# A change to a kernel

A Trainium2 kernel in raw Bass. Each change is traced through the code before it is run; then its result is given, and at the end why.

## The inputs

From the reference program:

~~~python
kernel_name = 'mk_seq_postln_d1_jaxref_r8_8a362b'
~~~

The reference program's inputs, by name, type and shape:

~~~text
L0_attn_x: float32 [16, 512, 128]
L0_attn_Wq: float32 [128, 128]
L0_attn_bq: float32 [128]
L0_attn_Wk: float32 [128, 128]
L0_attn_bk: float32 [128]
L0_attn_Wv: float32 [128, 128]
L0_attn_bv: float32 [128]
L0_attn_Wo: float32 [128, 128]
L0_attn_bo: float32 [128]
L0_attn_Wks: float32 [128]
L0_attn_bks: float32 []
L0_ffn_gate_w: float32 [8, 128]
L0_ffn_w1: float32 [8, 128, 128]
L0_ffn_w2: float32 [8, 128, 128]
L0_ffn_w3: float32 [8, 128, 128]
L0_ffn_w1s: float32 [1, 128, 128]
L0_ffn_w2s: float32 [1, 128, 128]
L0_ffn_w3s: float32 [1, 128, 128]
~~~

## The kernel

This version passes the check below. Parts that the changes do not touch are left out, as marked.

~~~python
from contextlib import ExitStack
import numpy as np
import concourse.bass as bass
from concourse import mybir
ALU = mybir.AluOpType
ACT = mybir.ActivationFunctionType
F32 = mybir.dt.float32
BF16 = mybir.dt.bfloat16
AX_X = mybir.AxisListType.X
P = 128
B, T, C = 16, 512, 128
HEADS = 16
HS = C // HEADS
KEEP = 64
QB = 64
NBLK = T // QB
NCAND = NBLK - 1
EXPERTS = 8
NE = EXPERTS + 1
HIDDEN = 128
TILES = T // P
SCALE = 1.0 / HS ** 0.5
EPS = 1e-5
MASKED = -1e30
KVS = 2 * C + 1
PAIRS = HEADS // 2
GRP = 4
SHARED = EXPERTS
ORDER = [SHARED] + list(range(EXPERTS))
CONST_PARTS = [("ident", P), ("seen", P), ("future", P), ("future0", P), ("before", P),
# ... lines 31 to 47 left out
def post_ln_layer(nc, x, x_t, wq_t, bq, w_kvs, b_kvs, wo_t, bo, gate_t, w1, w3, w2, consts, out):
    gate_dram = nc.dram_tensor("gate_dram", (2, EXPERTS, T), F32, kind="Internal").ap()
    with ExitStack() as ctx:
        def sb(name, shape, dt=F32):
            return ctx.enter_context(nc.sbuf_tensor(name, shape, dt))
        def bank(name):
            return ctx.enter_context(nc.psum_tensor(name, [P, 512], F32))
        def sem(name):
            return ctx.enter_context(nc.semaphore(name))
# ... lines 57 to 71 left out
        bias_all = sb("bias_all", [P, KVS])
        bias_new = sb("bias_new", [P, KVS])
        wo_sb = sb("wo_sb", [P, C])
        wo2 = sb("wo2", [P, 2, C])
        bo_sb = sb("bo_sb", [P, C])
        gate_w = sb("gate_w", [P, EXPERTS])
        w1_sb = sb("w1_sb", [P, NE, HIDDEN])
        w3_sb = sb("w3_sb", [P, NE, HIDDEN])
        w2_sb = sb("w2_sb", [P, NE, C])
        xt_sb = sb("xt_sb", [P, 2, T])
        xn_sb = sb("xn_sb", [P, 2, TILES, C])
        q_sb = sb("q_sb", [P, 2, T])
        qb_sb = sb("qb_sb", [P, 2, T], BF16)
        qbd = sb("qbd", [P, NBLK, HEADS, QB])
# ... lines 86 to 99 left out
        z1 = sb("z1", [P, TILES, C])
        stats = sb("stats", [P, TILES, 6])
        mv = sb("mv", [P, TILES, 2])
        rstd = sb("rstd", [P, TILES])
        eps = sb("eps", [P, TILES])
        var = sb("var", [P, TILES])
        var2 = sb("var2", [P, TILES])
        minus_half = sb("minus_half", [P, TILES])
        x1 = sb("x1", [P, 2, TILES, C])
        x1t = sb("x1t", [P, 2, T])
        lmax = sb("lmax", [P, TILES])
        lsub = sb("lsub", [P, TILES, EXPERTS])
        lexp = sb("lexp", [P, TILES, EXPERTS])
# ... lines 113 to 115 left out
        better = sb("better", [P, TILES, EXPERTS, EXPERTS])
        equal = sb("equal", [P, TILES, EXPERTS, EXPERTS])
        rank8 = sb("rank8", [P, TILES, EXPERTS])
        gate = sb("gate", [P, TILES, EXPERTS])
        gate_rows = sb("gate_rows", [EXPERTS, T])
        gate_b = sb("gate_b", [P, EXPERTS, T])
        xe = sb("xe", [P, 2, T])
        tanh_g = sb("tanh_g", [P, T])
        gated = sb("gated", [P, T])
        hid = sb("hid", [P, 2, T])
        z2 = sb("z2", [P, TILES, C])
        stats2 = sb("stats2", [P, TILES, 6])
        mv2 = sb("mv2", [P, TILES, 2])
        rstd2 = sb("rstd2", [P, TILES])
        y_sb = sb("y_sb", [P, 2, TILES, C])
        bank_a = bank("bank_a")
        bank_b = bank("bank_b")
        bank_kv = bank("bank_kv")
        bank_o = bank("bank_o")
        bank_m = bank("bank_m")
        bank_g = bank("bank_g")
        bank_u = bank("bank_u")
        bank_f = bank("bank_f")
        weights_in = sem("weights_in")
        xt_in = [sem("xt_in0"), sem("xt_in1")]
        xn_in = [sem("xn_in0"), sem("xn_in1")]
        qbd_in = [sem("qbd_in0"), sem("qbd_in1")]
        gate_out = sem("gate_out")
        gate_in = sem("gate_in")
        y_out = [sem("y_out0"), sem("y_out1")]
        tables_ready = sem("tables_ready")
        zeroed = sem("zeroed")
        half_set = sem("half_set")
        ones_zeroed = sem("ones_zeroed")
        q_done = sem("q_done")
        kv_done = sem("kv_done")
        tp_done = sem("tp_done")
        count_done = sem("count_done")
        a_done = sem("a_done")
# ... lines 155 to 157 left out
        x1t_done = sem("x1t_done")
        logit_done = sem("logit_done")
        gatet_done = sem("gatet_done")
        g_done = sem("g_done")
        u_done = sem("u_done")
# ... lines 163 to 165 left out
        kt_ready = sem("kt_ready")
        exp_done = sem("exp_done")
        x1t_ready = sem("x1t_ready")
        lexp_ready = sem("lexp_ready")
        gate_rows_ready = sem("gate_rows_ready")
        tanh_done = sem("tanh_done")
        kvs_ready = sem("kvs_ready")
        ties_done = sem("ties_done")
        beats_ready = sem("beats_ready")
        perm_ready = sem("perm_ready")
        mask_ready = sem("mask_ready")
        max_ready = sem("max_ready")
        weighted = sem("weighted")
# ... lines 179 to 181 left out
        stats_done = sem("stats_done")
        mv_ready = sem("mv_ready")
        x1_ready = sem("x1_ready")
        gate_step = sem("gate_step")
        lsub_ready = sem("lsub_ready")
        gate_ready = sem("gate_ready")
        xe_ready = sem("xe_ready")
        gated_done = sem("gated_done")
        hid_ready = sem("hid_ready")
        z2_ready = sem("z2_ready")
        stats2_done = sem("stats2_done")
        mv2_ready = sem("mv2_ready")
        waited = sem("waited")
        y_ready = sem("y_ready")
        res_ready = sem("res_ready")
        var_done = sem("var_done")
        rstd_ready = sem("rstd_ready")
        var2_done = sem("var2_done")
        rstd2_ready = sem("rstd2_ready")
        N_WEIGHTS = 12
        N_MASKED = 2 * NBLK
        PART = NBLK // 2
        QBD_DMAS = 2 * HEADS
        def wait(eng, s, count):
            if not (isinstance(count, int) and count <= 0):
                eng.wait_ge(s, count)
        class Seq:
            def __init__(self, n, half, d=0):
                self.n, self.half = n + (half + d) // 2, (half + d) % 2
                self.b = 2 * self.n + self.half
        LOOP_FROM, LOOP_TO = 2, B - 2
        def steps(eng, step):
            def peeled(b):
                step(b // 2, b % 2, lambda d: 0 <= b + d < B)
            for b in range(LOOP_FROM):
                peeled(b)
            with eng.Fori(0, (LOOP_TO - LOOP_FROM) // 2) as i:
                for half in range(2):
                    step(i + LOOP_FROM // 2, half, lambda d: True)
            for b in range(LOOP_TO, B + 2):
                peeled(b)
        block = ctx.enter_context(nc.Block())
        @block.sync
        def _(sp):
            loads = [(table[:], consts), (wq_sb[:], wq_t), (bq_sb[:], bq), (wkvs_sb[:], w_kvs),
                     (bias_all[:], b_kvs.to_broadcast([P, KVS])),
                     (bias_new[KEEP:P, :], b_kvs.to_broadcast([P - KEEP, KVS])),
                     (wo_sb[:], wo_t), (bo_sb[:], bo.to_broadcast([P, C])), (gate_w[:], gate_t),
                     (w1_sb[:], w1), (w3_sb[:], w3), (w2_sb[:], w2)]
            def load_xt(s):
                sp.dma_start(xt_sb[:, s.half, :], x_t[s.b]).then_inc(xt_in[s.half], 16)
            def load_xn(s):
                sp.dma_start(xn_sb[:, s.half, :, :],
                             x[s.b].rearrange("(t p) c -> p t c", p=P)).then_inc(xn_in[s.half], 16)
            def hold(s, count):
                wait(sp, s, count)
                sp.sem_inc(waited, 1)
            def spread_queries(s, part):
                blocks = slice(part * PART, (part + 1) * PART)
                for src, dst in ((q_sb, qbd), (qb_sb, qbd_bf)):
                    for h in range(HEADS):
                        rows = slice(h * HS, (h + 1) * HS)
                        sp.dma_start(dst[rows, blocks, h, :],
                                     src[rows, s.half, :].rearrange("p (k q) -> p k q", q=QB)[:, blocks, :]
                                     ).then_inc(qbd_in[part], 16)
            load_xt(Seq(0, 0))
            for dst, src in loads:
                sp.dma_start(dst, src).then_inc(weights_in, 16)
            load_xn(Seq(0, 0))
            sp.wait_ge(zeroed, 2)
            sp.wait_ge(q_ready, 1)
            spread_queries(Seq(0, 0), 0)
            def step(n, half, has):
                now, nxt, prev, prev2 = Seq(n, half), Seq(n, half, 1), Seq(n, half, -1), Seq(n, half, -2)
                if has(0):
                    hold(b_done, N_MASKED * now.b)
                    spread_queries(now, 1)
                if has(1):
                    hold(kv_done, NCAND * now.b)
                    load_xt(nxt)
                    hold(z1_ready, TILES * now.b)
                    load_xn(nxt)
                    hold(q_ready, nxt.b + 1)
                    hold(b_done, N_MASKED * now.b + NBLK)
                    spread_queries(nxt, 0)
                if has(-1):
                    hold(gate_rows_ready, prev.b + 1)
                    sp.dma_start(gate_dram[prev.half], gate_rows[:]).then_inc(gate_out, 16)
                    hold(gate_out, 16 * prev.b + 16)
                    hold(xe_ready, EXPERTS * prev.b)
                    sp.dma_start(gate_b[:].rearrange("p e t -> p (e t)"),
                                 gate_dram[prev.half].rearrange("e t -> (e t)").partition_broadcast(P)
                                 ).then_inc(gate_in, 16)
                if has(-2):
                    hold(y_ready, prev2.b + 1)
                    sp.dma_start(out[prev2.b].rearrange("(t p) c -> p t c", p=P),
                                 y_sb[:, prev2.half, :, :]).then_inc(y_out[prev2.half], 16)
            steps(sp, step)
            for half in range(2):
                sp.wait_ge(y_out[half], 16 * (B // 2))
        @block.gpsimd
        def _(pool):
            pool.memset(qbd[:], 0.0).then_inc(zeroed, 1)
            pool.memset(minus_half[:], -0.5).then_inc(half_set, 1)
            pool.memset(eps[:], EPS).then_inc(half_set, 1)
            pool.wait_ge(half_set, 2)
            pool.wait_ge(weights_in, 16 * N_WEIGHTS)
            def step(n, half, has):
                now, prev, prev2 = Seq(n, half), Seq(n, half, -1), Seq(n, half, -2)
                if has(0):
                    pool.wait_ge(xn_in[now.half], 16 * now.n + 16)
                    pool.tensor_tensor(xn_sb[:, now.half], xn_sb[:, now.half],
                                       bo_sb[:].unsqueeze(1).to_broadcast([P, TILES, C]),
                                       ALU.add).then_inc(res_ready, 1)
                if has(-1):
                    pool.wait_ge(mv_ready, prev.b + 1)
                    pool.tensor_tensor(var[:], mv[:, :, 1], eps[:], ALU.add).then_inc(var_done, 1)
                    pool.wait_ge(var_done, prev.b + 1)
                    pool.tensor_tensor(rstd[:], var[:], minus_half[:], ALU.pow).then_inc(rstd_ready, 1)
                if has(-2):
                    pool.wait_ge(mv2_ready, prev2.b + 1)
                    pool.tensor_tensor(var2[:], mv2[:, :, 1], eps[:], ALU.add).then_inc(var2_done, 1)
                    pool.wait_ge(var2_done, prev2.b + 1)
                    pool.tensor_tensor(rstd2[:], var2[:], minus_half[:], ALU.pow).then_inc(rstd2_ready, 1)
            steps(pool, step)
        @block.tensor
        def _(pe):
            def mm(out_, lhs, rhs, start=True, stop=True):
                return pe.matmul(out_, lhs, rhs, start=start, stop=stop, skip_group_check=True)
            m_reader = [None]
            def use_bank_m(reader, count_after):
                if m_reader[0]:
                    pe.wait_ge(*m_reader[0])
                m_reader[0] = (reader, count_after)
            def queries(s):
                pe.wait_ge(xt_in[s.half], 16 * s.n + 16)
                use_bank_m(q_ready, s.b + 1)
                mm(bank_m[:], wq_sb[:], xt_sb[:, s.half, :]).then_inc(q_done, 1)
            def project(s, c):
                wait(pe, mask_ready, NCAND * s.b + c - 1)
                if c == 1:
                    mm(bank_kv[:, 0:KVS], xt_sb[:, s.half, 0:P], wkvs_sb[:]).then_inc(kv_done, 1)
                    return
                mm(bank_kv[KEEP:P, 0:KVS], xt_sb[:, s.half, QB * c:QB * (c + 1)], wkvs_sb[:])
                pe.wait_ge(perm_ready, (NCAND - 1) * s.b + c - 1)
                mm(bank_kv[0:KEEP, 0:KVS], perm[:], kvs[:, c - 2, :]).then_inc(kv_done, 1)
            def turn(s, c):
                pe.wait_ge(kvs_ready, NCAND * s.b + c)
                pe.transpose(bank_kv[:, 3 * P:4 * P], kvs[:, c - 1, 2 * C:KVS].to_broadcast([P, P]), ident)
                use_bank_m(kt_ready, NCAND * s.b + c)
                pe.transpose(bank_m[:, 0:P], kvs[:, c - 1, 0:C], ident).then_inc(tp_done, 1)
            def count(s, c):
                pe.wait_ge(beats_ready, NCAND * s.b + c)
                mm(bank_kv[:, 3 * P:4 * P], seen_bf[:], beats[:], stop=False)
                mm(bank_kv[:, 3 * P:4 * P], ident_bf[:], future_bf[:], start=False).then_inc(count_done, 1)
            def logits_a(s, k, g):
                c = max(k, 1) - 1
# ... lines 339 to 352 left out
            def logits_b(s, k, g):
                c = max(k, 1) - 1
                wait(pe, exp_done, N_MASKED * s.b + 2 * k + g)
                mm(bank_b[:], kt[:, c, :], qbd[:, k, 8 * g:8 * g + 8, :].rearrange("p h q -> p (h q)"),
                   stop=False)
                mm(bank_b[:], mask[:, k, :], ident_bf[:].unsqueeze(1).to_broadcast([P, 4, P]),
                   start=False, stop=False)
                pe.wait_ge(max_ready, N_MASKED * s.b + 2 * k + g + 1)
                for p in range(4):
                    last = mm(bank_b[:, p * P:(p + 1) * P],
                              rowmax[:, k % 2, 4 * g + p:4 * g + p + 1].to_broadcast([P, P]),
                              negid_bf[:], start=False, stop=p == 3)
                last.then_inc(b_done, 1)
# ... lines 366 to 382 left out
            def project_out(s, j):
                pe.wait_ge(attn_ready, NBLK * s.b + 2 * j + 2)
                use_bank_m(z1_ready, TILES * s.b + j + 1)
                for h in range(2):
                    last = mm(bank_m[:, 0:C], attn[:, h].rearrange("p k q -> p (k q)"), wo2[:, h, :],
                              start=h == 0, stop=h == 1)
                last.then_inc(y_done, 1)
            def turn_x1(s):
                pe.wait_ge(x1_ready, s.b + 1)
                use_bank_m(x1t_ready, s.b + 1)
                for t in range(TILES):
                    last = pe.transpose(bank_m[:, t * P:(t + 1) * P], x1[:, s.half, t, :], ident)
                last.then_inc(x1t_done, 1)
            def gate_logits(s):
                pe.wait_ge(x1t_ready, s.b + 1)
                use_bank_m(lsub_ready, s.b + 1)
                for t in range(TILES):
                    last = mm(bank_m[:, EXPERTS * t:EXPERTS * (t + 1)], x1t[:, s.half, t * P:(t + 1) * P], gate_w[:])
                last.then_inc(logit_done, 1)
            def turn_gates(s):
                pe.wait_ge(gate_ready, s.b + 1)
                use_bank_m(gate_rows_ready, s.b + 1)
                for t in range(TILES):
                    last = pe.transpose(bank_m[0:EXPERTS, t * P:(t + 1) * P], gate[:, t, :], ident)
                last.then_inc(gatet_done, 1)
            def up(s, n):
                e = ORDER[n]
                wait(pe, hid_ready, NE * s.b + n)
                if n > 0:
                    pe.wait_ge(xe_ready, EXPERTS * s.b + n)
                src = x1t[:, s.half, :] if n == 0 else xe[:, n % 2, :]
                mm(bank_g[:], w1_sb[:, e, :], src).then_inc(g_done, 1)
                mm(bank_u[:], w3_sb[:, e, :], src).then_inc(u_done, 1)
            def down(s, n):
                e = ORDER[n]
                pe.wait_ge(hid_ready, NE * s.b + n + 1)
                if n == 0:
                    wait(pe, z2_ready, s.b)
                for t in range(TILES):
                    last = mm(bank_f[:, t * C:(t + 1) * C], hid[:, (s.half + n) % 2, t * P:(t + 1) * P], w2_sb[:, e, :],
                              start=n == 0 and t == 0, stop=n == NE - 1)
                if n == NE - 1:
                    last.then_inc(ffn_done, 1)
            pe.wait_ge(weights_in, 16 * N_WEIGHTS)
            pe.wait_ge(tables_ready, 1)
            queries(Seq(0, 0))
            project(Seq(0, 0), 1)
            turn(Seq(0, 0), 1)
            def step(n, half, has):
                now, nxt, prev, prev2 = Seq(n, half), Seq(n, half, 1), Seq(n, half, -1), Seq(n, half, -2)
                if has(0):
                    m_reader[0] = (kt_ready, NCAND * now.b + 1)
                for k in range(NBLK):
                    if has(0):
                        logits_a(now, k, 0)
                    if k < 6 and has(-2):
                        up(prev2, k + 2)
                    if k >= 6 and has(-1):
                        up(prev, k - 6)
                    if has(0):
                        logits_a(now, k, 1)
                    if k == 4 and has(-1):
                        turn_x1(prev)
                    if has(0) and k > 0:
                        logits_b(now, k - 1, 0)
                    if has(-1) and k == 0:
                        logits_b(prev, NBLK - 1, 0)
                    if has(0) and k < NCAND:
                        count(now, k + 1)
                    if k < 6 and has(-2):
                        down(prev2, k + 1)
                    if k == 6 and has(-2):
                        down(prev2, 8)
                    if k == 7 and has(-1):
                        down(prev, 0)
                    if has(0) and k > 0:
                        logits_b(now, k - 1, 1)
                    if has(-1) and k == 0:
                        logits_b(prev, NBLK - 1, 1)
                    if has(0) and k + 2 <= NCAND:
                        project(now, k + 2)
                    if has(1) and k == NBLK - 1:
                        project(nxt, 1)
                    if k in (4, 6) and has(0):
                        project_out(now, k // 2 - 2)
                    if k in (0, 2) and has(-1):
                        project_out(prev, k // 2 + 2)
                    if k >= 2 and has(0):
                        values(now, k - 2)
                    if k < 2 and has(-1):
                        values(prev, NBLK - 2 + k)
                    if has(0) and k + 2 <= NCAND:
                        turn(now, k + 2)
                    if has(1) and k == NBLK - 1:
                        turn(nxt, 1)
                    if k == 3 and has(1):
                        queries(nxt)
                    if k == 4 and has(-1):
                        gate_logits(prev)
                    if k == 5 and has(-2):
                        up(prev2, 8)
                        down(prev2, 7)
                    if k == 5 and has(-1):
                        turn_gates(prev)
            steps(pe, step)
        @block.scalar
        def _(act):
            act.wait_ge(weights_in, 16 * N_WEIGHTS)
            def queries(s):
                act.wait_ge(q_done, s.b + 1)
                act.activation(q_sb[:, s.half, :], bank_m[:], ACT.Identity, bias=bq_sb[:])
                act.activation(qb_sb[:, s.half, :], bank_m[:], ACT.Identity, bias=bq_sb[:]).then_inc(q_ready, 1)
            def pair_values(s, c):
                act.wait_ge(kvs_ready, NCAND * s.b + c)
                for pair in range(2):
                    last = act.activation(
                        vals[:, c - 1, pair].rearrange("p (g r i) -> p g r i", g=GRP, r=2)[:, :, pair, :],
                        kvs[:, c - 1, C:2 * C].rearrange("p (g r i) -> p g r i", g=GRP, r=2)[:, :, pair, :], ACT.Copy)
                last.then_inc(vals_ready, 1)
            def keys(s, c):
                act.wait_ge(tp_done, NCAND * s.b + c)
                act.activation(kt_bf[:, c - 1, :], bank_m[:, 0:P], ACT.Copy)
                act.activation(kt[:, c - 1, :], bank_m[:, 0:P], ACT.Copy).then_inc(kt_ready, 1)
            def exps(s, k, g):
                act.wait_ge(b_done, N_MASKED * s.b + 2 * k + g + 1)
                act.activation(probs[:, k % 2, 8 * g:8 * g + 8, :].rearrange("p h q -> p (h q)"),
                               bank_b[:], ACT.Exp, scale=SCALE).then_inc(exp_done, 1)
            def tanh(s, n):
                act.wait_ge(g_done, NE * s.b + n + 1)
                act.activation(tanh_g[:], bank_g[:], ACT.Tanh, scale=0.5).then_inc(tanh_done, 1)
            queries(Seq(0, 0))
            pair_values(Seq(0, 0), 1)
            keys(Seq(0, 0), 1)
            def step(n, half, has):
                now, nxt, prev, prev2 = Seq(n, half), Seq(n, half, 1), Seq(n, half, -1), Seq(n, half, -2)
                for k in range(NBLK):
                    if k < 6 and has(-2):
                        tanh(prev2, k + 2)
                    if k >= 6 and has(-1):
                        tanh(prev, k - 6)
                    if k == 4 and has(-1):
                        act.wait_ge(x1t_done, prev.b + 1)
                        act.activation(x1t[:, prev.half, :], bank_m[:], ACT.Copy).then_inc(x1t_ready, 1)
                    for g in range(2):
                        if has(0) and k > 0:
                            exps(now, k - 1, g)
                        if has(-1) and k == 0:
                            exps(prev, NBLK - 1, g)
                        if k == 5 and g == 0 and has(-1):
                            act.wait_ge(lsub_ready, prev.b + 1)
                            act.activation(lexp[:], lsub[:], ACT.Exp).then_inc(lexp_ready, 1)
                    if has(0) and k + 2 <= NCAND:
                        pair_values(now, k + 2)
                        keys(now, k + 2)
                    if has(1) and k == NBLK - 1:
                        pair_values(nxt, 1)
                        keys(nxt, 1)
                    if k == 3 and has(1):
                        queries(nxt)
                    if k == 5 and has(-2):
                        tanh(prev2, 8)
                    if k == 5 and has(-1):
                        act.wait_ge(gatet_done, prev.b + 1)
                        act.activation(gate_rows[:], bank_m[0:EXPERTS, :], ACT.Copy).then_inc(gate_rows_ready, 1)
            steps(act, step)
        @block.vector
        def _(dve):
            dve.memset(qbd_bf[:], 0.0).then_inc(zeroed, 1)
            dve.memset(vals[:], 0.0)
            dve.memset(ones_pair[:], 0.0).then_inc(ones_zeroed, 1)
            dve.memset(bias_new[0:KEEP, :], 0.0)
            dve.wait_ge(ones_zeroed, 1)
            for pair in range(2):
                dve.memset(ones_pair[:, pair, 16 * pair:16 * pair + 16], 1.0)
            dve.wait_ge(weights_in, 16 * N_WEIGHTS)
            dve.tensor_copy(ident_bf[:], ident)
            dve.tensor_scalar(negid_bf[:], ident, -1.0, None, ALU.mult)
# ... lines 560 to 565 left out
            def candidates(s, c):
                dve.wait_ge(kv_done, NCAND * s.b + c)
                bias = bias_all if c == 1 else bias_new
                dve.tensor_tensor(kvs[:, c - 1, :], bank_kv[:, 0:KVS], bias[:], ALU.add).then_inc(kvs_ready, 1)
            def ranks(s, c):
                dve.wait_ge(tp_done, NCAND * s.b + c)
                own = kvs[:, c - 1, 2 * C:KVS]
                dve.scalar_tensor_tensor(ties[:], bank_kv[:, 3 * P:4 * P], own, tables["before"],
                                         ALU.is_equal, ALU.mult).then_inc(ties_done, 1)
                dve.wait_ge(ties_done, NCAND * s.b + c)
                dve.scalar_tensor_tensor(beats[:], bank_kv[:, 3 * P:4 * P], own, ties[:],
                                         ALU.is_lt, ALU.add, accum_out=wins[:]).then_inc(beats_ready, 1)
                if c < NCAND:
                    dve.wait_ge(beats_ready, NCAND * s.b + c)
                    dve.tensor_scalar(perm[:], tables["slot"], wins[:], None, ALU.is_equal).then_inc(perm_ready, 1)
            def masks(s, c):
                dve.wait_ge(count_done, NCAND * s.b + c)
                dve.tensor_scalar(mask[:, c, :], bank_kv[:, 3 * P:4 * P], KEEP - 0.5, MASKED,
                                  ALU.is_ge, ALU.mult).then_inc(mask_ready, 1)
            def maxima(s, k, g):
                dve.wait_ge(a_done, N_MASKED * s.b + 2 * k + g + 1)
                dve.tensor_reduce(rowmax[:, k % 2, 4 * g:4 * g + 4],
                                  bank_a[:].rearrange("p (a j) -> p a j", a=4), AX_X, ALU.max).then_inc(max_ready, 1)
            def weigh(s):
                dve.wait_ge(exp_done, N_MASKED * s.b + 2)
                e = probs[0:QB, 0, :, :]
                dve.tensor_tensor(e, e, tables["times"][0:QB, :].unsqueeze(1).to_broadcast([QB, HEADS, QB]),
                                  ALU.mult).then_inc(weighted, 1)
            def normalise(s, k):
                dve.wait_ge(o_done, NBLK * s.b + k + 1)
                dve.reciprocal(rden[:].rearrange("p h q -> p (h q)"), bank_o[:, P:2 * P]).then_inc(rden_done, 1)
                dve.wait_ge(rden_done, NBLK * s.b + k + 1)
                dve.tensor_tensor(attn[:, :, k % 2, :], bank_o[:, 0:P].rearrange("p (h q) -> p h q", h=2),
                                  rden[:], ALU.mult).then_inc(attn_ready, 1)
            def residual(s, j):
                dve.wait_ge(y_done, TILES * s.b + j + 1)
                if j == 0:
                    dve.wait_ge(res_ready, s.b + 1)
                dve.tensor_tensor(z1[:, j, :], bank_m[:, 0:C], xn_sb[:, s.half, j, :], ALU.add).then_inc(z1_ready, 1)
            def layernorm_stats(s, z, z_sem, z_count, st, st_sem, mv_, mv_sem):
                dve.wait_ge(z_sem, z_count)
                for t in range(TILES):
                    dve.bn_stats(st[:, t, :], z[:, t, :]).then_inc(st_sem, 1)
                dve.wait_ge(st_sem, TILES * s.b + TILES)
                dve.sem_inc(waited, 1)
                for t in range(TILES):
                    last = dve.bn_aggr(mv_[:, t, :], st[:, t, :])
                last.then_inc(mv_sem, 1)
            def layernorm_apply(s, z, mv_, rstd_, rstd_sem, dst, dst_sem):
                dve.wait_ge(rstd_sem, s.b + 1)
                for t in range(TILES):
                    last = dve.tensor_scalar(dst[:, s.half, t, :], z[:, t, :], mv_[:, t, 0:1], rstd_[:, t:t + 1],
                                             ALU.subtract, ALU.mult)
                last.then_inc(dst_sem, 1)
            over_e = [P, TILES, EXPERTS]
            over_ee = [P, TILES, EXPERTS, EXPERTS]
            def gates_shift(s):
                logits = bank_m[:, 0:TILES * EXPERTS].rearrange("p (t e) -> p t e", e=EXPERTS)
                dve.wait_ge(logit_done, s.b + 1)
                dve.tensor_reduce(lmax[:], logits, AX_X, ALU.max).then_inc(gate_step, 1)
                dve.wait_ge(gate_step, 9 * s.b + 1)
                dve.tensor_tensor(lsub[:], logits, lmax[:].unsqueeze(2).to_broadcast(over_e),
                                  ALU.subtract).then_inc(lsub_ready, 1)
            def gates(s):
                at = [1]
                def step_of(ins):
                    at[0] += 1
                    ins.then_inc(gate_step, 1)
                    dve.wait_ge(gate_step, 9 * s.b + at[0])
                dve.wait_ge(lexp_ready, s.b + 1)
                step_of(dve.tensor_reduce(lsum[:], lexp[:], AX_X, ALU.add))
                step_of(dve.reciprocal(linv[:], lsum[:]))
                step_of(dve.tensor_tensor(score[:], lexp[:], linv[:].unsqueeze(2).to_broadcast(over_e), ALU.mult))
                other = score[:].unsqueeze(2).to_broadcast(over_ee)
                own = score[:].unsqueeze(3).to_broadcast(over_ee)
                step_of(dve.tensor_tensor(equal[:], other, own, ALU.is_equal))
                step_of(dve.tensor_tensor(equal[:].rearrange("p t e f -> p t (e f)"),
                                          equal[:].rearrange("p t e f -> p t (e f)"),
                                          tables["lower8"].unsqueeze(1).to_broadcast([P, TILES, EXPERTS ** 2]),
                                          ALU.mult))
                step_of(dve.tensor_tensor(better[:], other, own, ALU.is_gt))
                step_of(dve.tensor_tensor(better[:], better[:], equal[:], ALU.add))
                step_of(dve.tensor_reduce(rank8[:], better[:], AX_X, ALU.add))
                dve.scalar_tensor_tensor(gate[:], rank8[:], 1.5, score[:], ALU.is_lt, ALU.mult).then_inc(gate_ready, 1)
            def scale_x(s, n):
                if n == 1:
                    dve.wait_ge(gate_in, 16 * s.b + 16)
                dve.tensor_tensor(xe[:, n % 2, :], x1t[:, s.half, :], gate_b[:, ORDER[n], :],
                                  ALU.mult).then_inc(xe_ready, 1)
            def hidden(s, n):
                dve.wait_ge(tanh_done, NE * s.b + n + 1)
                dve.scalar_tensor_tensor(gated[:], tanh_g[:], 1.0, bank_g[:],
                                         ALU.add, ALU.mult).then_inc(gated_done, 1)
                dve.wait_ge(u_done, NE * s.b + n + 1)
                dve.wait_ge(gated_done, NE * s.b + n + 1)
                dve.scalar_tensor_tensor(hid[:, (s.half + n) % 2, :], gated[:], 0.5, bank_u[:],
                                         ALU.mult, ALU.mult).then_inc(hid_ready, 1)
            candidates(Seq(0, 0), 1)
            ranks(Seq(0, 0), 1)
            def step(n, half, has):
                now, nxt, prev, prev2 = Seq(n, half), Seq(n, half, 1), Seq(n, half, -1), Seq(n, half, -2)
                for k in range(NBLK):
                    if k == 5 and has(-1):
                        gates_shift(prev)
                    if has(0):
                        maxima(now, k, 0)
                    if k == 6 and has(-2):
                        hidden(prev2, 8)
                    if k == 7 and has(-1):
                        scale_x(prev, 1)
                    if k < 6 and has(-2):
                        scale_x(prev2, k + 3)
                    if has(0):
                        maxima(now, k, 1)
                    if k == 3 and has(-1):
                        layernorm_apply(prev, z1, mv, rstd, rstd_ready, x1, x1_ready)
                    if k == 7 and has(-2):
                        layernorm_apply(prev2, z2, mv2, rstd2, rstd2_ready, y_sb, y_ready)
                    if k < 6 and has(-2):
                        hidden(prev2, k + 2)
                    if has(0) and k < NCAND:
                        masks(now, k + 1)
                    if k >= 6 and has(-1):
                        hidden(prev, k - 6)
                    if k == 7 and has(-1):
                        scale_x(prev, 2)
                    if k == 1 and has(0):
                        weigh(now)
                    if k == 5 and has(-1):
                        gates(prev)
                    if has(0) and k + 2 <= NCAND:
                        candidates(now, k + 2)
                    if has(1) and k == NBLK - 1:
                        candidates(nxt, 1)
                    if k in (4, 6) and has(0):
                        residual(now, k // 2 - 2)
                    if k in (0, 2) and has(-1):
                        residual(prev, k // 2 + 2)
                    if k >= 2 and has(0):
                        normalise(now, k - 2)
                    if k < 2 and has(-1):
                        normalise(prev, NBLK - 2 + k)
                    if has(0) and k + 2 <= NCAND:
                        ranks(now, k + 2)
                    if has(1) and k == NBLK - 1:
                        ranks(nxt, 1)
                    if k == 2 and has(-1):
                        layernorm_stats(prev, z1, z1_ready, TILES * prev.b + TILES, stats, stats_done, mv, mv_ready)
                    if k == 6 and has(-2):
                        dve.wait_ge(ffn_done, prev2.b + 1)
                        dve.tensor_tensor(z2[:], bank_f[:].rearrange("p (t c) -> p t c", c=C), x1[:, prev2.half],
                                          ALU.add).then_inc(z2_ready, 1)
                        layernorm_stats(prev2, z2, z2_ready, prev2.b + 1, stats2, stats2_done, mv2, mv2_ready)
            steps(dve, step)
def kernel(**inputs):
# ... lines 721 to 741 left out
    args = [nc.dram_tensor(n, v.shape, mybir.dt.from_np(v.dtype), kind="ExternalInput").ap() for n, v in arrays.items()]
    args.append(nc.dram_tensor("out_y", (B, T, C), F32, kind="ExternalOutput").ap())
# ... lines 744 to 747 left out
~~~

## The check

Each version is built for the chip and then run in the instruction-level simulator with its race detector on. The run must end, and the outputs must be finite and agree with the reference within bounds. A version can fail by a data race, a semaphore race, a deadlock, NaN or inf, wrong values, a read of memory that it has not written, or a refusal by the build. The simulator fills memory that was never written with NaN and refuses most reads of bytes that still belong to an earlier tile.

## Change 1, to the kernel above

~~~diff
--- before.py
+++ after.py
@@ -6,6 +6,7 @@
 ACT = mybir.ActivationFunctionType
 F32 = mybir.dt.float32
 BF16 = mybir.dt.bfloat16
+F32R = mybir.dt.float32r
 AX_X = mybir.AxisListType.X
 P = 128
 B, T, C = 16, 512, 128
@@ -75,8 +76,8 @@
         wo2 = sb("wo2", [P, 2, C])
         bo_sb = sb("bo_sb", [P, C])
         gate_w = sb("gate_w", [P, EXPERTS])
-        w1_sb = sb("w1_sb", [P, NE, HIDDEN])
-        w3_sb = sb("w3_sb", [P, NE, HIDDEN])
+        w_hi = sb("w_hi", [P, 2, NE, HIDDEN], F32R)
+        w_lo = sb("w_lo", [P, 2, NE, HIDDEN], F32R)
         w2_sb = sb("w2_sb", [P, NE, C])
         xt_sb = sb("xt_sb", [P, 2, T])
         xn_sb = sb("xn_sb", [P, 2, TILES, C])
@@ -119,11 +120,15 @@
         gate = sb("gate", [P, TILES, EXPERTS])
         gate_rows = sb("gate_rows", [EXPERTS, T])
         gate_b = sb("gate_b", [P, EXPERTS, T])
-        xe = sb("xe", [P, 2, T])
+        xe = sb("xe", [P, T])
+        x_hi = sb("x_hi", [P, 2, T], F32R)
+        x_lo = sb("x_lo", [P, 2, T], F32R)
         tanh_g = sb("tanh_g", [P, T])
         gated = sb("gated", [P, T])
         hid = sb("hid", [P, 2, T])
         z2 = sb("z2", [P, TILES, C])
+        w_in = gate_b[:].rearrange("p e t -> p (e t)")[:, 0:2 * NE * HIDDEN].rearrange(
+            "p (w e h) -> p w e h", w=2, e=NE)
         stats2 = sb("stats2", [P, TILES, 6])
         mv2 = sb("mv2", [P, TILES, 2])
         rstd2 = sb("rstd2", [P, TILES])
@@ -145,6 +150,8 @@
         y_out = [sem("y_out0"), sem("y_out1")]
         tables_ready = sem("tables_ready")
         zeroed = sem("zeroed")
+        w_hi_ready = sem("w_hi_ready")
+        w_lo_ready = sem("w_lo_ready")
         half_set = sem("half_set")
         ones_zeroed = sem("ones_zeroed")
         q_done = sem("q_done")
@@ -169,6 +176,7 @@
         lexp_ready = sem("lexp_ready")
         gate_rows_ready = sem("gate_rows_ready")
         tanh_done = sem("tanh_done")
+        x_hi_ready = sem("x_hi_ready")
         kvs_ready = sem("kvs_ready")
         ties_done = sem("ties_done")
         beats_ready = sem("beats_ready")
@@ -185,7 +193,6 @@
         gate_step = sem("gate_step")
         lsub_ready = sem("lsub_ready")
         gate_ready = sem("gate_ready")
-        xe_ready = sem("xe_ready")
         gated_done = sem("gated_done")
         hid_ready = sem("hid_ready")
         z2_ready = sem("z2_ready")
@@ -198,6 +205,8 @@
         rstd_ready = sem("rstd_ready")
         var2_done = sem("var2_done")
         rstd2_ready = sem("rstd2_ready")
+        xe_ready = sem("xe_ready")
+        x_lo_ready = sem("x_lo_ready")
         N_WEIGHTS = 12
         N_MASKED = 2 * NBLK
         PART = NBLK // 2
@@ -227,7 +236,7 @@
                      (bias_all[:], b_kvs.to_broadcast([P, KVS])),
                      (bias_new[KEEP:P, :], b_kvs.to_broadcast([P - KEEP, KVS])),
                      (wo_sb[:], wo_t), (bo_sb[:], bo.to_broadcast([P, C])), (gate_w[:], gate_t),
-                     (w1_sb[:], w1), (w3_sb[:], w3), (w2_sb[:], w2)]
+                     (w_in[:, 0], w1), (w_in[:, 1], w3), (w2_sb[:], w2)]
             def load_xt(s):
                 sp.dma_start(xt_sb[:, s.half, :], x_t[s.b]).then_inc(xt_in[s.half], 16)
             def load_xn(s):
@@ -264,14 +273,6 @@
                     hold(q_ready, nxt.b + 1)
                     hold(b_done, N_MASKED * now.b + NBLK)
                     spread_queries(nxt, 0)
-                if has(-1):
-                    hold(gate_rows_ready, prev.b + 1)
-                    sp.dma_start(gate_dram[prev.half], gate_rows[:]).then_inc(gate_out, 16)
-                    hold(gate_out, 16 * prev.b + 16)
-                    hold(xe_ready, EXPERTS * prev.b)
-                    sp.dma_start(gate_b[:].rearrange("p e t -> p (e t)"),
-                                 gate_dram[prev.half].rearrange("e t -> (e t)").partition_broadcast(P)
-                                 ).then_inc(gate_in, 16)
                 if has(-2):
                     hold(y_ready, prev2.b + 1)
                     sp.dma_start(out[prev2.b].rearrange("(t p) c -> p t c", p=P),
@@ -285,24 +286,66 @@
             pool.memset(minus_half[:], -0.5).then_inc(half_set, 1)
             pool.memset(eps[:], EPS).then_inc(half_set, 1)
             pool.wait_ge(half_set, 2)
-            pool.wait_ge(weights_in, 16 * N_WEIGHTS)
+            pool.wait_ge(w_hi_ready, 1)
+            pool.tensor_tensor(w_lo[:], w_in, w_hi[:], ALU.subtract).then_inc(w_lo_ready, 1)
+            pool.wait_ge(w_lo_ready, 1)
+            def scale_x(s, n):
+                if n == 1:
+                    pool.wait_ge(gate_in, 16 * s.b + 16)
+                    wait(pool, x_lo_ready, NE * s.b)
+                else:
+                    pool.wait_ge(x_lo_ready, NE * s.b + n)
+                pool.tensor_tensor(xe[:], x1t[:, s.half, :], gate_b[:, ORDER[n], :], ALU.mult).then_inc(xe_ready, 1)
+            def split_x(s, n):
+                src = x1t[:, s.half, :] if n == 0 else xe[:]
+                half_ = (s.half + n) % 2
+                pool.wait_ge(x_hi_ready, NE * s.b + n + 1)
+                pool.tensor_tensor(x_lo[:, half_, :], src, x_hi[:, half_, :], ALU.subtract).then_inc(x_lo_ready, 1)
+            def gates_to_dram(s):
+                pool.wait_ge(gate_rows_ready, s.b + 1)
+                pool.sem_inc(waited, 1)
+                pool.dma_start(gate_dram[s.half], gate_rows[:]).then_inc(gate_out, 16)
+            def gates_to_all(s):
+                pool.wait_ge(gate_out, 16 * s.b + 16)
+                wait(pool, xe_ready, EXPERTS * s.b)
+                pool.sem_inc(waited, 1)
+                pool.dma_start(gate_b[:].rearrange("p e t -> p (e t)"),
+                               gate_dram[s.half].rearrange("e t -> (e t)").partition_broadcast(P)
+                               ).then_inc(gate_in, 16)
             def step(n, half, has):
                 now, prev, prev2 = Seq(n, half), Seq(n, half, -1), Seq(n, half, -2)
-                if has(0):
-                    pool.wait_ge(xn_in[now.half], 16 * now.n + 16)
-                    pool.tensor_tensor(xn_sb[:, now.half], xn_sb[:, now.half],
-                                       bo_sb[:].unsqueeze(1).to_broadcast([P, TILES, C]),
-                                       ALU.add).then_inc(res_ready, 1)
-                if has(-1):
-                    pool.wait_ge(mv_ready, prev.b + 1)
-                    pool.tensor_tensor(var[:], mv[:, :, 1], eps[:], ALU.add).then_inc(var_done, 1)
-                    pool.wait_ge(var_done, prev.b + 1)
-                    pool.tensor_tensor(rstd[:], var[:], minus_half[:], ALU.pow).then_inc(rstd_ready, 1)
-                if has(-2):
-                    pool.wait_ge(mv2_ready, prev2.b + 1)
-                    pool.tensor_tensor(var2[:], mv2[:, :, 1], eps[:], ALU.add).then_inc(var2_done, 1)
-                    pool.wait_ge(var2_done, prev2.b + 1)
-                    pool.tensor_tensor(rstd2[:], var2[:], minus_half[:], ALU.pow).then_inc(rstd2_ready, 1)
+                for k in range(NBLK):
+                    if k < 5 and has(-2):
+                        scale_x(prev2, k + 3)
+                        split_x(prev2, k + 3)
+                    if k == 0 and has(0):
+                        pool.wait_ge(xn_in[now.half], 16 * now.n + 16)
+                        pool.tensor_tensor(xn_sb[:, now.half], xn_sb[:, now.half],
+                                           bo_sb[:].unsqueeze(1).to_broadcast([P, TILES, C]),
+                                           ALU.add).then_inc(res_ready, 1)
+                    if k == 2 and has(-1):
+                        pool.wait_ge(mv_ready, prev.b + 1)
+                        pool.tensor_tensor(var[:], mv[:, :, 1], eps[:], ALU.add).then_inc(var_done, 1)
+                        pool.wait_ge(var_done, prev.b + 1)
+                        pool.tensor_tensor(rstd[:], var[:], minus_half[:], ALU.pow).then_inc(rstd_ready, 1)
+                    if k == 4 and has(-2):
+                        scale_x(prev2, 8)
+                        split_x(prev2, 8)
+                    if k == 5 and has(-1):
+                        gates_to_dram(prev)
+                        split_x(prev, 0)
+                        gates_to_all(prev)
+                    if k == 6 and has(-1):
+                        scale_x(prev, 1)
+                        split_x(prev, 1)
+                    if k == 6 and has(-2):
+                        pool.wait_ge(mv2_ready, prev2.b + 1)
+                        pool.tensor_tensor(var2[:], mv2[:, :, 1], eps[:], ALU.add).then_inc(var2_done, 1)
+                        pool.wait_ge(var2_done, prev2.b + 1)
+                        pool.tensor_tensor(rstd2[:], var2[:], minus_half[:], ALU.pow).then_inc(rstd2_ready, 1)
+                    if k == 7 and has(-1):
+                        scale_x(prev, 2)
+                        split_x(prev, 2)
             steps(pool, step)
         @block.tensor
         def _(pe):
@@ -408,11 +451,14 @@
             def up(s, n):
                 e = ORDER[n]
                 wait(pe, hid_ready, NE * s.b + n)
-                if n > 0:
-                    pe.wait_ge(xe_ready, EXPERTS * s.b + n)
-                src = x1t[:, s.half, :] if n == 0 else xe[:, n % 2, :]
-                mm(bank_g[:], w1_sb[:, e, :], src).then_inc(g_done, 1)
-                mm(bank_u[:], w3_sb[:, e, :], src).then_inc(u_done, 1)
+                pe.wait_ge(x_lo_ready, NE * s.b + n + 1)
+                if isinstance(s.b, int) and s.b == 0 and n == 0:
+                    pe.wait_ge(w_lo_ready, 1)
+                hi, lo = x_hi[:, (s.half + n) % 2, :], x_lo[:, (s.half + n) % 2, :]
+                for w, (bank_, done) in enumerate(((bank_g, g_done), (bank_u, u_done))):
+                    mm(bank_[:], w_hi[:, w, e, :], hi, stop=False)
+                    mm(bank_[:], w_hi[:, w, e, :], lo, start=False, stop=False)
+                    mm(bank_[:], w_lo[:, w, e, :], hi, start=False).then_inc(done, 1)
             def down(s, n):
                 e = ORDER[n]
                 pe.wait_ge(hid_ready, NE * s.b + n + 1)
@@ -442,7 +488,9 @@
                     if has(0):
                         logits_a(now, k, 1)
                     if k == 4 and has(-1):
-                        turn_x1(prev)
+                        gate_logits(prev)
+                    if k == 5 and has(-1):
+                        turn_gates(prev)
                     if has(0) and k > 0:
                         logits_b(now, k - 1, 0)
                     if has(-1) and k == 0:
@@ -467,6 +515,9 @@
                         project_out(now, k // 2 - 2)
                     if k in (0, 2) and has(-1):
                         project_out(prev, k // 2 + 2)
+                    if k == 5 and has(-2):
+                        up(prev2, 8)
+                        down(prev2, 7)
                     if k >= 2 and has(0):
                         values(now, k - 2)
                     if k < 2 and has(-1):
@@ -475,15 +526,10 @@
                         turn(now, k + 2)
                     if has(1) and k == NBLK - 1:
                         turn(nxt, 1)
-                    if k == 3 and has(1):
+                    if k == 3 and has(-1):
+                        turn_x1(prev)
+                    if k == 4 and has(1):
                         queries(nxt)
-                    if k == 4 and has(-1):
-                        gate_logits(prev)
-                    if k == 5 and has(-2):
-                        up(prev2, 8)
-                        down(prev2, 7)
-                    if k == 5 and has(-1):
-                        turn_gates(prev)
             steps(pe, step)
         @block.scalar
         def _(act):
@@ -510,6 +556,15 @@
             def tanh(s, n):
                 act.wait_ge(g_done, NE * s.b + n + 1)
                 act.activation(tanh_g[:], bank_g[:], ACT.Tanh, scale=0.5).then_inc(tanh_done, 1)
+            def upper_x(s, n):
+                wait(act, u_done, NE * s.b + n - 1)
+                if n > 0:
+                    act.wait_ge(xe_ready, EXPERTS * s.b + n)
+                else:
+                    act.wait_ge(x1t_ready, s.b + 1)
+                src = x1t[:, s.half, :] if n == 0 else xe[:]
+                act.activation(x_hi[:, (s.half + n) % 2, :], src, ACT.Copy).then_inc(x_hi_ready, 1)
+            act.activation(w_hi[:], w_in, ACT.Copy).then_inc(w_hi_ready, 1)
             queries(Seq(0, 0))
             pair_values(Seq(0, 0), 1)
             keys(Seq(0, 0), 1)
@@ -520,30 +575,38 @@
                         tanh(prev2, k + 2)
                     if k >= 6 and has(-1):
                         tanh(prev, k - 6)
+                    if k < 5 and has(-2):
+                        upper_x(prev2, k + 3)
                     if k == 4 and has(-1):
-                        act.wait_ge(x1t_done, prev.b + 1)
-                        act.activation(x1t[:, prev.half, :], bank_m[:], ACT.Copy).then_inc(x1t_ready, 1)
+                        act.wait_ge(lsub_ready, prev.b + 1)
+                        act.activation(lexp[:], lsub[:], ACT.Exp).then_inc(lexp_ready, 1)
                     for g in range(2):
                         if has(0) and k > 0:
                             exps(now, k - 1, g)
                         if has(-1) and k == 0:
                             exps(prev, NBLK - 1, g)
                         if k == 5 and g == 0 and has(-1):
-                            act.wait_ge(lsub_ready, prev.b + 1)
-                            act.activation(lexp[:], lsub[:], ACT.Exp).then_inc(lexp_ready, 1)
+                            act.wait_ge(gatet_done, prev.b + 1)
+                            act.activation(gate_rows[:], bank_m[0:EXPERTS, :], ACT.Copy).then_inc(gate_rows_ready, 1)
                     if has(0) and k + 2 <= NCAND:
                         pair_values(now, k + 2)
                         keys(now, k + 2)
                     if has(1) and k == NBLK - 1:
                         pair_values(nxt, 1)
                         keys(nxt, 1)
-                    if k == 3 and has(1):
+                    if k == 3 and has(-1):
+                        act.wait_ge(x1t_done, prev.b + 1)
+                        act.activation(x1t[:, prev.half, :], bank_m[:], ACT.Copy).then_inc(x1t_ready, 1)
+                    if k == 4 and has(1):
                         queries(nxt)
+                    if k == 4 and has(-2):
+                        upper_x(prev2, 8)
                     if k == 5 and has(-2):
                         tanh(prev2, 8)
                     if k == 5 and has(-1):
-                        act.wait_ge(gatet_done, prev.b + 1)
-                        act.activation(gate_rows[:], bank_m[0:EXPERTS, :], ACT.Copy).then_inc(gate_rows_ready, 1)
+                        upper_x(prev, 0)
+                    if k >= 6 and has(-1):
+                        upper_x(prev, k - 5)
             steps(act, step)
         @block.vector
         def _(dve):
@@ -647,11 +710,6 @@
                 step_of(dve.tensor_tensor(better[:], better[:], equal[:], ALU.add))
                 step_of(dve.tensor_reduce(rank8[:], better[:], AX_X, ALU.add))
                 dve.scalar_tensor_tensor(gate[:], rank8[:], 1.5, score[:], ALU.is_lt, ALU.mult).then_inc(gate_ready, 1)
-            def scale_x(s, n):
-                if n == 1:
-                    dve.wait_ge(gate_in, 16 * s.b + 16)
-                dve.tensor_tensor(xe[:, n % 2, :], x1t[:, s.half, :], gate_b[:, ORDER[n], :],
-                                  ALU.mult).then_inc(xe_ready, 1)
             def hidden(s, n):
                 dve.wait_ge(tanh_done, NE * s.b + n + 1)
                 dve.scalar_tensor_tensor(gated[:], tanh_g[:], 1.0, bank_g[:],
@@ -665,34 +723,26 @@
             def step(n, half, has):
                 now, nxt, prev, prev2 = Seq(n, half), Seq(n, half, 1), Seq(n, half, -1), Seq(n, half, -2)
                 for k in range(NBLK):
-                    if k == 5 and has(-1):
-                        gates_shift(prev)
                     if has(0):
                         maxima(now, k, 0)
-                    if k == 6 and has(-2):
-                        hidden(prev2, 8)
-                    if k == 7 and has(-1):
-                        scale_x(prev, 1)
-                    if k < 6 and has(-2):
-                        scale_x(prev2, k + 3)
                     if has(0):
                         maxima(now, k, 1)
-                    if k == 3 and has(-1):
-                        layernorm_apply(prev, z1, mv, rstd, rstd_ready, x1, x1_ready)
-                    if k == 7 and has(-2):
-                        layernorm_apply(prev2, z2, mv2, rstd2, rstd2_ready, y_sb, y_ready)
+                    if k == 4 and has(-1):
+                        gates_shift(prev)
                     if k < 6 and has(-2):
                         hidden(prev2, k + 2)
                     if has(0) and k < NCAND:
                         masks(now, k + 1)
                     if k >= 6 and has(-1):
                         hidden(prev, k - 6)
-                    if k == 7 and has(-1):
-                        scale_x(prev, 2)
+                    if k == 3 and has(-1):
+                        layernorm_apply(prev, z1, mv, rstd, rstd_ready, x1, x1_ready)
+                    if k == 7 and has(-2):
+                        wait(dve, y_out[prev2.half], 16 * prev2.n)
+                        dve.sem_inc(waited, 1)
+                        layernorm_apply(prev2, z2, mv2, rstd2, rstd2_ready, y_sb, y_ready)
                     if k == 1 and has(0):
                         weigh(now)
-                    if k == 5 and has(-1):
-                        gates(prev)
                     if has(0) and k + 2 <= NCAND:
                         candidates(now, k + 2)
                     if has(1) and k == NBLK - 1:
@@ -701,6 +751,8 @@
                         residual(now, k // 2 - 2)
                     if k in (0, 2) and has(-1):
                         residual(prev, k // 2 + 2)
+                    if k == 5 and has(-2):
+                        hidden(prev2, 8)
                     if k >= 2 and has(0):
                         normalise(now, k - 2)
                     if k < 2 and has(-1):
@@ -709,6 +761,8 @@
                         ranks(now, k + 2)
                     if has(1) and k == NBLK - 1:
                         ranks(nxt, 1)
+                    if k == 4 and has(-1):
+                        gates(prev)
                     if k == 2 and has(-1):
                         layernorm_stats(prev, z1, z1_ready, TILES * prev.b + TILES, stats, stats_done, mv, mv_ready)
                     if k == 6 and has(-2):
~~~

### Trace

1. Hunks in order.
- `F32R` is added; `w1_sb`/`w3_sb` give way to F32R `w_hi`/`w_lo`.
- `xe` loses a slot; two-slot `x_hi`/`x_lo` appear; `w_in` is a view over `gate_b`.
- New semaphores: `w_hi_ready`, `w_lo_ready`, `x_hi_ready`, `x_lo_ready`; `xe_ready` moves.
- SP loads w1/w3 into `w_in` and loses both gate DMAs.
- Pool gains the weight split, `scale_x`, `split_x` and the gate DMAs, spread over k.
- PE: `up` becomes three F32R matmuls per bank; `turn_x1`, `gate_logits`, `turn_gates`, `queries`, `up(8)` and `down(7)` move.
- ACT gains `upper_x` and the w_hi copy; x1t, exp, gate_rows and queries move.
- DVE loses `scale_x`, moves gates, layernorm_apply and `hidden(8)`, and gains a `y_out` wait.

2. Does the `w_in` alias fit, and is it read before being overwritten? It takes 2*9*128 = 2304 of `gate_b`'s 8*512 = 4096 floats. ACT copies it after `weights_in` reaches 192. Pool waits `w_hi_ready`, reads it for `w_lo`, then waits `w_lo_ready` before any step. The first `gate_b` DMA is Pool's own, at step 1, k=5. Both readers have finished. Pool's missing `weights_in` wait is carried by `w_hi_ready`, which also covers `bo_sb`.

3. Are the x slots safe? The slot is (b+n)%2, the parity of 9b+n. `upper_x` waits `u_done >= 9b+n-1`, so ups through n-2 have finished. For b=0 this gives -1 and 0 at n=0,1, which are skipped on unused slots. For b=1, n=0 it waits 8: ups 0..7 of b=0, while up 8 still uses the other slot. `split_x` writes `x_lo` after `x_hi_ready >= 9b+n+1`, inheriting that wait. `x_hi[n-2]` was also read by Pool, but up n-2 waited for `x_lo_ready`, so that read is finished too.

4. Is a single `xe` enough? Its readers are ACT `upper_x(n-1)` and Pool `split_x(n-1)`. For n=5, `scale_x` waits `x_lo_ready >= 9b+5`, which counts splits 0..4; split 4 itself waited for ACT's fifth increment. For n=1 the wait of 9b covers the previous sequence's split 8, the last reader. The eight-per-sequence `xe_ready` count matches `EXPERTS * s.b + n`, since n=0 reads `x1t`.

5. Do the call orders match the counts? Pool's step runs prev2 3..7 at k=0..4, 8 at k=4, then prev 0, 1, 2 at k=5,6,7. ACT's `upper_x` runs the same order. PE runs up 2..7 at k=0..5, 8 at k=5, then prev 0,1. In step 17 only prev2 remains, and 3..8 follow 0..2 from step 16.

6. Gate DMAs on Pool: is completion waited for? `gates_to_dram` follows `gate_rows_ready`; `gates_to_all` waits `gate_out >= 16b+16` before reading `gate_dram`. The Trainium skill (DMA: Bandwidth & Descriptors) says the full completion count, not a shared queue, orders a dependent DMA; that wait is present. `gate_b` is overwritten after `xe_ready >= 8b`, all its readers. ACT rewrites `gate_rows` a sequence later, after `upper_x(prev,1)` waited `xe_ready`, which Pool raises after `gate_out` and `gate_in`. Each semaphore has one DMA in flight.

7. Bank m. Step k=3: turn(5), turn_x1. k=4: gate_logits waits `x1t_ready`, project_out(0) waits `lsub_ready`, turn(6) waits `z1_ready`, queries waits `kt_ready`. k=5: turn_gates waits `q_ready`, turn(7) waits `gate_rows_ready`. Then project_out(1), and at k=7 turn(nxt,1), whose reader is the one each step restores. ACT and DVE read in this same order, so no reader meets a rewrite.

8. Can the moves at k=3/4 form a cycle? turn_x1 needs `x1_ready`; DVE applies it at k=3 after hidden(5) and masks(4), both supplied by earlier PE work. Its rstd comes from Pool k=2 after split 5. gate_logits follows logits_a(4,1), so maxima(4,1) precedes `gates_shift` without a loop. ACT waits `lsub_ready` before exps(3,0), while PE issues gate_logits before logits_b(3,0). gates at DVE k=4 needs only that exp. What logits_a waits for is left out.

9. Can k=5 cycle? ACT's tanh(8) comes after keys(7), needing turn(7), which follows up(8), down(7) and values(3) on PE. up(8) needs hidden(7), placed early in DVE k=5. DVE blocks at hidden(8), but turn(7) needs candidates(7), already before it, and project(7) needs ranks(6). ACT gate_rows needs turn_gates, before logits_b(4,0), and gates ran at k=4. values is left out; printed normalise(2) precedes this point. PE down(8), k=6, follows hidden(8).

10. Can Pool stall the rest? k=5 split(prev,0) needs ACT after tanh(8), which needs no further Pool work because split 8 is at k=4. ACT's `upper_x(8)` needs u_done for ups 0..6, issued by k=4. PE up(prev,0) at k=6 gets split 0. Pool k=6 does split 1 before waiting for mv2, so PE's k=7 up is free; rstd2 then releases DVE k=7.

11. `hid` and `bank_f`: hidden(8) reuses the slot of down(6), issued before up(8). up(prev,0) follows down(7), and up(prev,1) follows down(8). MATMULs complete in program order per the Trainium skill (TensorE: Matmul & The Clock Gate), so `u_done` covers those reads. down(prev,0) waits z2_ready.

12. Did removing SP waits expose `y_sb`? DVE now waits `y_out[half] >= 16*prev2.n`: 0 for b=0, 16 for b=2, 112 for b=14. Those are exactly the prior stores of that half. `waited` is incremented by three engines, but no printed line waits on it.

13. `x1t` reuse two sequences later: ACT itself waited for the last `xe_ready`, and split 0 was joined through x_lo. PE's gate_logits was joined through lsub. No reader remains.

14. Legality and values. Both matmul operands are F32R, each written as F32R by ACT Copy or Pool subtract, all in SBUF; output is 512 fp32 in one bank. hi*hi + hi*lo + lo*hi drops only the small lo*lo term. Routing still uses fp32 `x1t` and `gate_w`. Start is true once per group, and bank_g's previous readers are covered by `hid_ready`. Whether a builder rule objects to Pool mixing F32 and F32R is not stated by the Trainium skill.

15. Space: +9216 for weights, +8192 for x_hi/x_lo, -2048 for xe gives +15360 bytes. The total cannot be formed with declarations left out; the printed buffers leave considerable room.

16. Forecast: no fault follows from the printed lines. The riskiest new access is the one-slot `xe` rewrite across ACT and Pool, closed by `pool.wait_ge(x_lo_ready, NE * s.b + n)`. Residual risk lies in F32R handling and the tight k=5 ordering. A pass is expected.

Verdict before the run: it passes the check (chance of passing: 79 in 100).

### Result

The version passed the check.

## Why change 1 passed

A near version failed with a data race:

~~~text
RaceCondition: Single-core race (core 0)
WRITE(y_sb) without proper synchronization with prior op READ(y_sb) that updates y_out0 to 112, but this WRITE only waited on y_out0 >= 96. The prior op is SDMA packets on HWDGE queue of SP (qSPDynamicHW) engines 0,1,2,3,4,5,6,7,8,9,10,11,12,13,14,15 (#1048 on engine 0).
Prior Instruction I-544 :  SP DMACopy out=[dt.float32@out_y_set+786432:[[128, 128], [16384, 4], [1, 128]]] in=[dt.float32@y_sb_set:[[1024, 128], [128, 4], [1, 128]]] queue=qSPDynamicHW mode=Copy oob_is_err=True cce_op=AluOpType.bypass single_packet=False ant_dge_precooked=True  update:S[y_out0]+=16
[cut]
~~~

From that version to this one:

~~~diff
--- before.py
+++ after.py
@@ -739,4 +739,6 @@
                         layernorm_apply(prev, z1, mv, rstd, rstd_ready, x1, x1_ready)
                     if k == 7 and has(-2):
+                        wait(dve, y_out[prev2.half], 16 * prev2.n)
+                        dve.sem_inc(waited, 1)
                         layernorm_apply(prev2, z2, mv2, rstd2, rstd2_ready, y_sb, y_ready)
                     if k == 1 and has(0):
~~~

The easiest break is `y_sb`. DVE rewrites one half for sequence b while the SP store of b-2 may still read it. Before the change no DVE wait named `y_out`. SP's `gate_b` DMA followed that store in its queue, and DVE's `scale_x(prev, 1)` waited `gate_in` before `layernorm_apply(prev2, ...)`. The change moves the gate DMAs to Pool and `scale_x` off DVE, so this SP-queue evidence is gone.

The near version fails there. Offset 786432 is 12*65536, so the reader is b=12's store, raising `y_out0` to 112. The writer is likely b=14's `layernorm_apply`; the message does not print the second instruction. The credited 96 likely comes from b=15's `load_xn`, issued after b=10's store but before b=12's. Later SP DMAs are the 8-partition query spreads, which cannot cover all 16 engines, and b=13's store, on which DVE has no wait there.

`wait(dve, y_out[prev2.half], 16 * prev2.n)` waits for 16*7 = 112 at b=14, exactly the missing count. The rule comes from the message, and the DMA page agrees that the ordering to rely on is the DMA's own full completion count. Smaller b were likely covered by later full-width loads.

The trace in hindsight. The forecast was right. Step 12 decided it: it asked about `y_sb` and recounted the new wait as 0, 16 and 112, the last being the count the near version lacked. It did not name the lost link, the SP `gate_b` DMA with DVE's `gate_in` wait, and step 16 ranked `xe` as the riskiest access instead. Steps 8 and 9 rested partly on the left-out `logits_a` and `values`. The run settles the doubts on ordering at k=5, on Pool mixing F32 with F32R in step 14, and on space in step 15, for the build and simulator only; the chip was not run.

To carry over. When DMAs or the waits on them move to another engine's queue, check which buffers were protected only because a later DMA on the old queue was awaited, and count the direct completion wait up to the last trips, where later loads no longer follow.
